# A change to a kernel

A Trainium2 kernel in Tile. Each change is traced through the code before it is run; then its result is given, and at the end why.

## The inputs

From the reference program:

~~~python
kernel_name = 'mk_macaron_d4_jaxref_r8_7e680e'
~~~

The reference program's inputs, by name, type and shape:

~~~text
L0_attn_x: float32 [4, 1024, 128]
L0_attn_Wq: float32 [128, 128]
L0_attn_Wk: float32 [128, 128]
L0_attn_Wv: float32 [128, 128]
L0_attn_Wfc: float32 [128, 128]
L0_ffn_router_w: float32 [8, 128]
L0_ffn_w1: float32 [8, 512, 128]
L0_ffn_b1: float32 [8, 512]
L0_ffn_w2: float32 [8, 128, 512]
L0_ffn_b2: float32 [8, 128]
L1_attn_w_qkv: float32 [128, 384]
L1_attn_w_out: float32 [128, 128]
L1_attn_b_out: float32 [128]
L1_ffn_w_gate: int32 [384, 128]
L1_ffn_w_up: int32 [384, 128]
L1_ffn_w_down: int32 [128, 384]
L2_attn_Wq: float32 [128, 128]
L2_attn_bq: float32 [128]
L2_attn_Wk: float32 [128, 128]
L2_attn_bk: float32 [128]
L2_attn_Wv: float32 [128, 128]
L2_attn_bv: float32 [128]
L2_attn_gamma: float32 []
L2_ffn_router_w: float32 [128, 8]
L2_ffn_router_b: float32 [8]
L2_ffn_w1: float32 [8, 128, 512]
L2_ffn_b1: float32 [8, 512]
L2_ffn_w2: float32 [8, 512, 128]
L2_ffn_b2: float32 [8, 128]
L3_attn_time_maa_x: float32 [128]
L3_attn_time_maa_w: float32 [128]
L3_attn_time_maa_k: float32 [128]
L3_attn_time_maa_v: float32 [128]
L3_attn_time_maa_r: float32 [128]
L3_attn_time_maa_g: float32 [128]
L3_attn_time_maa_w1: float32 [128, 160]
L3_attn_time_maa_w2: float32 [5, 32, 128]
L3_attn_time_decay: float32 [128]
L3_attn_time_decay_w1: float32 [128, 64]
L3_attn_time_decay_w2: float32 [64, 128]
L3_attn_time_faaaa: float32 [16, 8]
L3_attn_W_r: float32 [128, 128]
L3_attn_W_k: float32 [128, 128]
L3_attn_W_v: float32 [128, 128]
L3_attn_W_g: float32 [128, 128]
L3_attn_W_o: float32 [128, 128]
L3_attn_ln_gamma: float32 [128]
L3_attn_ln_beta: float32 [128]
L3_ffn_W_r: float32 [128, 128]
L3_ffn_W_k: float32 [128, 128]
L3_ffn_W_v: float32 [128, 128]
L3_ffn_mu_r: float32 [128]
L3_ffn_mu_k: float32 [128]
~~~

## The kernel

This version passes the check below. Parts that the changes do not touch are left out, as marked.

~~~python
# ... lines 1 to 5 stand in the diff
from concourse import mybir
from concourse._compat import with_exitstack
F32 = mybir.dt.float32
F32R = mybir.dt.float32r
I32 = mybir.dt.int32
BF16 = mybir.dt.bfloat16
AF = mybir.ActivationFunctionType
ALU = mybir.AluOpType
AX = mybir.AxisListType
P = 128
B, S, D = 4, 1024, 128
NH, HD = 16, 8
NE, FC = 8, 4
NT = S // P
HALF = 512
# ... lines 21 to 25 left out
MOE_W = 2 * FC * P + FC + D
HIDC = 3
RING = 4
# ... lines 29 to 34 left out
    for _, a in items:
# ... lines 36 to 41 left out
def _where(items):
    at, out = 0, {}
    for name, a in items:
        shape = np.shape(a)
# ... lines 46 to 54 left out
    c0 = [
        ("ident", np.eye(P, dtype=f)),
        ("mean", np.full((P, P), 1.0 / P, f)),
        ("rev", np.broadcast_to((8 - n8).astype(f), (P, 8))),
        ("below", (p[:, None] < p[None, :]).astype(f)),
        ("ones", np.ones((P, P), f)),
# ... lines 61 to 75 left out
    sin, cos = np.sin(angles).astype(f), np.cos(angles).astype(f)
    sign = np.where(dd < HD // 2, -1.0, 1.0).astype(f)
    c1 = [
        ("cos", cos.T[dd // 2]),
        ("sin", sin.T[dd // 2] * sign[:, None]),
    ]
# ... lines 82 to 84 left out
    h, turned = p // HD, np.arange(2)[None, :, None]
# ... lines 86 to 99 left out
def _packs(i):
    bc = np.broadcast_to
# ... lines 102 to 108 left out
    l0a = [
        ("wqkv", np.concatenate([i["L0_attn_Wq"].T, i["L0_attn_Wk"].T, wv], 1)),
        ("wfc", i["L0_attn_Wfc"].T),
    ]
# ... lines 113 to 118 left out
    turned = [2 * d + 1 if d < HD // 2 else 2 * d - HD for d in range(HD)]
    heads = lambda w, order: w.reshape(P, NH, HD)[..., order].reshape(P, D)
    straight = list(range(HD))
    l1a = [
        ("wq", heads(w[:, :D], straight)),
        ("wqt", heads(w[:, :D], turned)),
        ("wk", heads(w[:, D : 2 * D], straight)),
        ("wkt", heads(w[:, D : 2 * D], turned)),
        ("wv", w[:, 2 * D :]),
# ... lines 128 to 152 left out
    at = np.arange(P)
# ... lines 154 to 167 left out
        ("wo", a["W_o"][turn]),
        ("lng", _col(a["ln_gamma"][turn])),
        ("lnb", _col(a["ln_beta"][turn])),
    ]
    return {
        **_constants(),
# ... lines 174 to 183 stand in the diff
        self.n = 0
    def name(self, s):
# ... lines 186 to 194 stand in the diff
        self.nc.tensor.transpose(out, column.to_broadcast([P, P]), self.c0["ident"])
    def load(self, name, pool=None, tag=None, pieces=1):
        src = self.packs[name]
        n = src.shape[1]
        sb = self.t(pool or self.wpool, [P, n], tag or name, dtype=src.dtype)
        step = n // pieces
        for i in range(pieces):
            c = slice(i * step, n if i == pieces - 1 else (i + 1) * step)
            (self.nc.sync if i % 2 == 0 else self.nc.gpsimd).dma_start(out=sb[:, c], in_=src[:, c])
        parts = {}
        for part, (at, size, shape) in self.where[name].items():
            v = sb[: shape[0], at : at + size]
            if len(shape) == 3:
                v = v.rearrange("p (a b) -> p a b", b=shape[2])
            parts[part] = v
        return parts
    def add_half(self, b, c, o):
        X = self.X[b]
# ... lines 213 to 219 left out
    def scales(self, pool, wp, sq, tag, tiles=NT):
        n = min(P, HALF // tiles)
        var = self.t(pool, [P, tiles, n], "bank")
        for i in range(tiles):
            self.mm(var[:, i, :], sq[:, i * P : (i + 1) * P], self.c0["mean"][:, 0:n])
        var = var[:, :, 0]
        std = self.t(wp, [P, tiles], tag + "std")
        self.nc.scalar.activation(std, var, AF.Sqrt, bias=self.eps_ln)
# ... lines 228 to 230 left out
    def route(self, ps, wp, m, batches, out):
        nc, c0 = self.nc, self.c0
# ... lines 233 to 235 left out
        blocks = blocks_of(gt)
        column = c0["column"][:, 0:blocks]
        one = lambda shape, tag, dtype=F32: self.t(wp, shape, tag, dtype, bufs=1)
        kept = lambda shape, tag, dtype=F32: self.t(wp, shape, tag + mark, dtype, bufs=1)
        bank = lambda shape: self.t(ps, list(shape), "bank")
        rows = self.tc.dram_tile([gt * P, D], F32, name=self.name("rows"))
        L = one([P, gt, NE], "g_l")
        for n, b in enumerate(batches):
            X = self.X[b]
# ... lines 245 to 267 left out
        full = [P, gt, NE]
        small = lambda tag: one([P, gt, 1], tag)
        wide = lambda a: a.to_broadcast(full)
        rev = wide(c0["rev"].unsqueeze(1))
        pick = one([P, 2, gt, NE], "g_pick")
        at = one(full, "g_at")
# ... lines 274 to 289 left out
        flat = taken.rearrange("p e i -> p (e i)")
# ... lines 291 to 293 left out
        tiles = counts[:, 1, :]
        upto = one([P, NE, gt], "g_upto")
        v.tensor_tensor_scan(upto.rearrange("p e i -> p (e i)"), c0["ones"][:, 0 : NE * gt], tiles, 0.0, ALU.mult, ALU.add)
        of = one([P, NE, 1], "g_of")
        v.tensor_reduce(of, tiles.rearrange("p (e i) -> p e i", i=gt), AX.X, ALU.add)
        sq = [P, NE, gt]
        cmp = one(sq, "g_cmp")
        v.tensor_tensor(cmp, of.to_broadcast(sq), c0["full"][:, 0:gt].unsqueeze(1).to_broadcast(sq), ALU.is_gt)
        nb = one([P, NE, 1], "g_nb")
        v.tensor_reduce(nb, cmp, AX.X, ALU.add)
        ends = one([P, NE, 1], "g_ends")
# ... lines 305 to 314 left out
        slot = one([P, 2 * gt, 1], "g_slot", I32)
# ... lines 316 to 320 left out
        lane, col = one([P, 2 * gt, 1], "g_lane"), one([P, 2 * gt, 1], "g_col")
# ... lines 322 to 325 left out
        past = one(sh, "g_past")
# ... lines 327 to 332 left out
        expert = kept([1, blocks, 1], "g_expert", I32)
# ... lines 334 to 338 left out
        v.tensor_scalar(cols[:, :, 0, :], at_col, c0["place"], None, ALU.mult)
        v.tensor_tensor(cols[:, :, 1, :], at_col, c0["tile"][:, 0 : 2 * gt].unsqueeze(2).to_broadcast(sh), ALU.mult)
        yield 3
        held = bank((P, 2, blocks))
        for q in range(2 * gt // 4):
            sh = [P, 4, P]
            lanes = self.t(wp, sh, "g_lanes", BF16)
# ... lines 346 to 356 left out
        source = kept([P, blocks], "g_source", U32)
        v.scalar_tensor_tensor(source, w, 0.0, far, ALU.max, ALU.subtract)
        v.scalar_tensor_tensor(far, w, -0.5, c0[f"spare{len(batches)}"], ALU.is_lt, ALU.mult)
        target = kept([P, blocks], "g_target", U32)
        v.tensor_tensor(target, w, far, ALU.add)
        e = small("g_e")
        v.tensor_tensor(e, m1, m2, ALU.subtract)
        nc.scalar.activation(e, e, AF.Tanh, scale=0.5)
        p1, p2 = (self.t(self.res, [P, gt, 1], tag + mark) for tag in ("g_p1", "g_p2"))
        v.tensor_scalar(p1, e, 0.5, 0.5, ALU.mult, ALU.add)
        v.tensor_scalar(p2, e, -0.5, 0.5, ALU.mult, ALU.add)
# ... lines 368 to 374 stand in the diff
        rows, source, target, expert = (plan[k] for k in ("rows", "source", "target", "expert"))
        res = plan["res"] = self.tc.dram_tile([2 * gt * P + blocks * P, D], F32, name=self.name("res"))
        group = self.name("scatter")
        at = lambda ap: bass.IndirectOffsetOnAxis(ap=ap, axis=0)
# ... lines 379 to 390 stand in the diff
            )
            tp = bank((P, P))
            nc.tensor.transpose(tp, xg, self.c0["ident"])
            x = self.t(wp, [P, P], "e_x", bufs=3)
            (nc.scalar.copy if aside else nc.vector.tensor_copy)(x, tp)
            return k, w, x
# ... lines 397 to 403 left out
        def down(k, w, h):
            o = bank((P, D))
            if aside:
                self.mm(o, self.c0["ones"][0:1, :], w[0:1, MOE_W - D :], stop=False)
# ... lines 408 to 410 left out
                    start=fc == 0 and not aside, stop=fc == FC - 1,
                )
            return k, w, o
        def leave(k, w, o):
            y = self.t(wp, [P, D], "e_y", bufs=6)
            if aside:
# ... lines 417 to 427 stand in the diff
                leave(*held[2])
            following = fetch(k) if k < blocks else None
            held = [following, *[step(*x) if x else None for step, x in zip((up, down), held)]]
            yield 2.6 if k < blocks else 1
    def combine(self, ps, wp, batches, b, plan):
        nc = self.nc
        gt = len(batches) * NT
# ... lines 435 to 438 left out
        for c in range(2):
            y.append(self.t(wp, [P, NT, D], f"c_y{c}", bufs=1))
# ... lines 441 to 453 left out
    def l0_attn(self, ps, wp, m, b):
        nc = self.nc
        v = nc.vector
        X = self.X[b]
        scale = 1.0 / math.sqrt(HD)
        bank = lambda shape=(P, HALF): self.t(ps, list(shape), "bank")
        sq = self.t(wp, [P, S], "sq", bufs=1)
        for h in range(2):
            c = slice(h * HALF, (h + 1) * HALF)
            cen = bank()
            self.mm(cen, self.c0["center"], X[:, c])
            nc.scalar.activation(sq[:, c], cen, AF.Square)
        r = self.scales(ps, wp, sq, "a")
        yield 4
# ... lines 468 to 474 stand in the diff
        qkvs = [projected(i) for i in range(QT)]
        def weighed(n):
            sc = self.t(wp, [P, QT, NH, NH], "sc")
            for j in range(QT):
                qkv = qkvs[QT * n + j]
                q = qkv[:, 0, :].rearrange("p (h d) -> p h d", d=HD)
                k = qkv[:, 1, :].rearrange("p (t d) -> p t d", d=HD)
                sh = [P, NH, NH, HD]
                pr = self.t(wp, sh, "prod")
                v.tensor_tensor(pr, q.unsqueeze(2).to_broadcast(sh), k.unsqueeze(1).to_broadcast(sh), ALU.mult)
                v.tensor_reduce(sc[:, j], pr, AX.X, ALU.add)
                if len(qkvs) < NT:
                    qkvs.append(projected(len(qkvs)))
                yield 4.6
            rows = [P, QT * NH, NH]
            flat = sc.rearrange("p a h t -> p (a h) t")
# ... lines 491 to 496 left out
        def summed(n):
# ... lines 498 to 503 left out
            for j in range(QT):
                values = qkvs[QT * n + j][:, 2, :].rearrange("p (d t) -> p d t", d=HD)
# ... lines 506 to 510 left out
            flat = o.rearrange("p a h d -> p (a h) d")
# ... lines 512 to 526 left out
        last = summed(1)
# ... lines 528 to 533 left out
    def l1_weights(self):
        nc = self.nc
        with self.tc.tile_pool(name="l1int", bufs=1) as ip:
            raw = self.load("l1f", ip)
            out = {}
            for k, r in raw.items():
                out[k] = self.t(self.wpool, [P, HIDC, P], f"l1f_{k}")
                flat = r if len(r.shape) == 2 else r.rearrange("p a b -> p (a b)")
# ... lines 542 to 545 left out
    def l1_ffn(self, ps, wp, m, b):
        nc, c0 = self.nc, self.c0
        X = self.X[b]
        bank = lambda shape=(P, HALF): self.t(ps, list(shape), "bank")
        halves = [slice(h * HALF, (h + 1) * HALF) for h in range(2)]
        sq, xc = self.t(wp, [P, S], "sq", bufs=1), self.t(wp, [P, S], "xc", bufs=1)
        for c in halves:
            cen = bank()
# ... lines 554 to 558 left out
        for hf, c in enumerate(halves):
            bc = bank((P, 4, P))
# ... lines 561 to 563 left out
            xn = self.t(wp, [P, HALF], "xn", bufs=1)
            nc.vector.tensor_tensor(xn, xc[:, c], bc.rearrange("p i t -> p (i t)"), ALU.mult)
            h = self.t(wp, [P, HIDC, HALF], "h", bufs=1)
            for i in range(HIDC):
                g = bank()
                self.mm(g, m["wg"][:, i, :], xn)
                s = self.t(wp, [P, HALF], "s")
                nc.scalar.activation(s, g, AF.Silu)
                u = bank()
                self.mm(u, m["wu"][:, i, :], xn)
                nc.vector.tensor_tensor(h[:, i, :], s, u, ALU.mult)
                yield 2
            o = bank()
            for i in range(HIDC):
                self.mm(o, m["wd"][:, i, :], h[:, i, :], start=i == 0, stop=i == HIDC - 1)
            self.add_half(b, c, o)
            yield 3
    def l1_rings(self, pool):
# ... lines 582 to 588 stand in the diff
            fill.memset(z, 0.0)
        fill.memset(self.ring["one"][0].bitcast(F32), 1.0)
# ... lines 591 to 638 stand in the diff
            vp = bank((P, 4, D))
            for i in range(4):
                self.mm(vp[:, i, :], xn[:, i * P : (i + 1) * P], m["wv"])
            nc.scalar.copy(self.ring["vd"][b % 2][:, 4 * hf : 4 * hf + 4, :], vp)
            yield 2
    def l1_spread(self, n):
        b, g4 = n // 4, n % 4
        for i, to in enumerate(("qz", "kz")):
            rows = self.stacks[b][i][4 * g4 : 4 * g4 + 4].rearrange("h a d s -> (h a d) s")
            self.nc.sync.dma_start(out=self.ring[to][n % RING].bitcast(F32), in_=rows)
    def l1_attn(self, m, c1, f):
        nc = self.nc
        scale = HD ** -0.5
        LEAD = 11
        v = nc.vector
# ... lines 654 to 660 stand in the diff
            enter(self.tc.manual_schedule(engines={PE}))
            two = lambda shape=(P, S): self.t(p1, list(shape), "two")
            qz, kz, tops, (ones,) = (self.ring[tag] for tag in ("qz", "kz", "top", "one"))
            va = [self.t(wp, [P, NT, 4, 32], f"va{i}", bufs=1) for i in range(RING)]
            ons = {}
            def values_of(n):
                b, g4 = n // 4, n % 4
                nc.gpsimd.tensor_copy(
                    va[n % RING][:, :, :, 1 : 1 + HD],
                    self.ring["vd"][b % 2][:, :, 32 * g4 : 32 * g4 + 32].rearrange("p t (h d) -> p t h d", d=HD),
                )
            def greatest(unit, pair, nm):
                n, (c, it, h) = unit // 16, (unit // 8, unit % 8 // 2, unit % 2)
                at = (c % 2 * 4 + it) * P
                s = two((P, 2, HALF))
                for j in range(2):
                    rows = slice(64 * pair + 32 * j, 64 * pair + 32 * j + 32)
# ... lines 678 to 693 left out
            def scores(unit, pair, sh, es):
                n, jt, at = unit // 16, unit % 8, unit // 8 % 2 * HALF
                rows = [slice(32 * g, 32 * g + 32) for g in (2 * pair, 2 * pair + 1)]
# ... lines 697 to 704 left out
            def values(unit, o, es, half):
                n, jt = unit // 16, unit % 8
                c = slice(half * HALF // 2, (half + 1) * HALF // 2)
                for g in range(4):
                    self.mm(
                        o[32 * g : 32 * g + 32, c], va[n % RING][:, jt, g, :], es[g][:, c],
                        start=jt == 0 and half == 0, stop=jt == NT - 1 and half == 1,
                    )
            def normalized(chunk, o):
# ... lines 714 to 733 left out
                if g4 == 3:
# ... lines 735 to 747 left out
                    X = self.X[b]
# ... lines 749 to 769 left out
            def feed(b, hf):
# ... lines 771 to 773 left out
                cen, sq, xc = bank(), one("f_sq"), one("f_xc")
# ... lines 775 to 778 left out
                var = bank((P, 4, P))
                for i in range(4):
                    self.mm(var[:, i, :], sq[:, i * P : (i + 1) * P], self.c0["mean"])
                var = var[:, :, 0]
# ... lines 783 to 786 left out
                bc, xn, hs = bank(), one("f_xn"), []
# ... lines 788 to 803 left out
                for i in range(HIDC):
                    self.mm(o, f["wd"][:, i, :], hs[i], start=i == 0, stop=i == HIDC - 1)
                v.scalar_tensor_tensor(X[:, c], o, 0.25, X[:, c], ALU.mult, ALU.add)
                yield
            def chain(*parts):
                for first, part in parts:
                    while at < first:
                        yield
                    for _ in part:
                        yield
                        yield
# ... lines 815 to 821 stand in the diff
            for n in range(RING):
                values_of(n)
            units = B * 4 * 16
            running, nms, shs, pending, o = [chain(*coming)], {}, {}, None, None
            for k in range(units + LEAD + 1):
                at = k
                first = k if k < units else None
                second = k - LEAD if 0 <= k - LEAD < units else None
                if k % 16 == 2 and RING <= k // 16 + 1 < 4 * B:
                    self.l1_spread(k // 16 + 1)
                    values_of(k // 16 + 1)
                if k == 1:
                    running.append(chain(*late))
# ... lines 835 to 859 left out
        one = lambda shape, tag: self.t(wp, shape, tag, bufs=1)
# ... lines 861 to 876 left out
        nc, c0 = self.nc, self.c0
        v = nc.vector
        bank = lambda shape=(P, HALF): self.t(ps, list(shape), "bank")
        one = lambda tag, shape=(P, HALF): self.t(wp, list(shape), tag, bufs=1)
        cen = bank()
        self.mm(cen, c0["center"], X)
        sq, xc, xn, k = (one(tag) for tag in ("sq", "xc", "xn", "k"))
# ... lines 884 to 887 left out
        bc = bank((P, 4, P))
# ... lines 889 to 899 left out
    def l2_attn(self, ps, wp, m, decay, b):
        nc = self.nc
        v = nc.vector
        X = self.X[b]
        gp, G, grow = decay
        bank = lambda shape=(P, HALF): self.t(ps, list(shape), "bank")
# ... lines 906 to 945 left out
        nc, c0 = self.nc, self.c0
        x = self.X[b][:, h * HALF : (h + 1) * HALF]
        cen = self.t(ps, [P, HALF], "bank")
        self.mm(cen, c0["center"], x)
        sq, xc = self.t(tmp, [P, HALF], "n_sq"), self.t(tmp, [P, HALF], "n_xc")
        nc.scalar.activation(sq, cen, AF.Square)
        nc.scalar.copy(xc, cen)
        var = self.t(ps, [P, 4, P], "bank")
        for i in range(4):
            self.mm(var[:, i, :], sq[:, i * P : (i + 1) * P], c0["mean"])
        var = var[:, :, 0]
        std, r = self.t(tmp, [P, 4], "n_std"), self.t(tmp, [P, 4], "n_r")
        nc.scalar.activation(std, var, AF.Sqrt, bias=self.eps_ln)
        nc.vector.reciprocal(r, std)
        bc = self.t(ps, [P, 4, P], "bank")
        for i in range(4):
            self.spread(bc[:, i, :], r[:, i : i + 1])
        xn = self.t(wp, [P, HALF + 1], "xn", bufs=3)
# ... lines 964 to 981 left out
    def l3_ffn(self, ps, tmp, wp, m, b, h, seen):
        nc = self.nc
        bank = lambda: self.t(ps, [P, HALF], "bank")
        one = lambda tag: self.t(wp, [P, HALF], tag, bufs=1)
        X = self.X[b][:, h * HALF : (h + 1) * HALF]
        xn = seen[h] = self.normed(ps, tmp, wp, b, h, seen[h - 1] if h else None)
# ... lines 988 to 1011 left out
    def together(self, matmuls, after=None):
        order = mybir.DependencyInfo(mybir.DependencyClass.NoSync, mybir.DependencyReason.DATA)
        for out, lhsT, rhs, start, stop in reversed(matmuls):
            i = self.nc.tensor.matmul(out, lhsT, rhs, start=start, stop=stop).ins
            if after is not None:
                self.tc.add_manual_dep(i, after.name, order, reason="side by side")
# ... lines 1018 to 1022 left out
        bank = lambda shape=(P, HALF): self.t(ps, list(shape), "bank")
        one = lambda tag, rows=P, bufs=1: self.t(wp, [rows, HALF], tag, bufs=bufs)
        xn = seen[h] = self.normed(ps, tmp, wp, b, h, seen[h - 1] if h else None)
# ... lines 1026 to 1066 left out
        act(wdec, wdec, AF.Exp, scale=-1.0)
# ... lines 1068 to 1085 left out
        held = []
# ... lines 1087 to 1120 left out
    def l3_finish(self, ps, wp, m, c3, b, h, given):
# ... lines 1122 to 1124 left out
        bank = lambda shape=(P, HALF): self.t(ps, list(shape), "bank")
        X = self.X[b][:, h * HALF : (h + 1) * HALF]
        cen = bank()
        self.mm(cen, c3["gcenter"], y)
        sq, yc = self.t(wp, [P, HALF], "t1", bufs=1), self.t(wp, [P, HALF], "t2", bufs=1)
        act(sq, cen, AF.Square)
        nc.scalar.copy(yc, cen)
        var = bank((P, 4, P))
        for i in range(4):
            self.mm(var[:, i, :], sq[:, i * P : (i + 1) * P], c3["gmean"])
        var = var[:, :, 0:NH]
        std, rs = self.t(wp, [P, 4, NH], "gstd"), self.t(wp, [P, 4, NH], "grs")
        act(std, var, AF.Sqrt, bias=self.eps_gn)
        v.reciprocal(rs, std)
        wide = self.t(wp, [P, 4, HD, NH], "t3", bufs=1)
        nc.scalar.copy(wide, rs.unsqueeze(2).to_broadcast([P, 4, HD, NH]))
        yield 5
        bc = bank((P, 4, P))
        for i in range(4):
            nc.tensor.transpose(bc[:, i, :], wide[:, i].rearrange("p j h -> p (j h)"), self.c0["ident"])
        v.tensor_tensor(yc, yc, bc.rearrange("p i t -> p (i t)"), ALU.mult)
        v.tensor_tensor(yc, yc, g, ALU.mult)
        o = bank()
        self.mm(o, m["olnb"], g, stop=False)
        self.mm(o, m["olng"], yc, start=False)
# ... lines 1150 to 1156 stand in the diff
                enter(self.psum(name, n)) for name, n in (("l3wave", 2), ("l3acc", 1), ("l3tail", 2), ("l3prep", 3))
            )
            tmp, *front = (enter(sb(name, side="right")) for name in ("l3tmp", "l3even", "l3odd"))
            rec, *end = (enter(sb(name)) for name in ("l3rec", "l3ends0", "l3ends1"))
            given, carries, seen = {}, {}, {}
            start = lambda f, *a: lambda: f(*a)
            units = [(b + i, h) for b in range(0, B, 2) for h in range(2) for i in range(2)]
            fronts, recs, ends = ([], []), [], ([], [])
            for b, h in units:
                u = f"{b}{h}"
                mine = given[b, h] = {}
                wp, wend = front[b % 2], end[b % 2]
# ... lines 1169 to 1179 left out
    def lanes(self, *lanes):
        lanes = [list(lane) for lane in lanes]
        clock, active, done = [0.0] * len(lanes), [None] * len(lanes), set()
        while any(lanes) or any(active):
            ready = []
            for n, lane in enumerate(lanes):
                if active[n] is None and lane and done.issuperset(lane[0][1]):
                    name, _, start = lane.pop(0)
                    active[n] = (name, start())
                    clock[n] = max(clock[n], min([clock[o] for o in range(len(lanes)) if o != n and active[o]] or [0]))
                if active[n]:
                    ready.append((clock[n], n))
            _, n = min(ready)
            cost = next(active[n][1], None)
            if cost is None:
                done.add(active[n][0])
                active[n] = None
            else:
                clock[n] += cost
    def macaron(self, name, moe, func, groups, marks, more, late=()):
        weights, (side, main), wp = self.packs[name + "m"], (self.side, self.main), self.fp
        plans = {}
        def plan(n, group):
            return plans.setdefault((n, group), {"mark": marks[n, group]})
        def route(n, group, *after, ps=side):
            return f"route{n}{group[0]}", after, lambda: self.route(ps, wp, moe, group, plan(n, group))
        def experts(n, group):
            names = (f"route{n}{group[0]}",)
            return f"experts{n}{group[0]}", names, lambda: self.experts(main, wp, weights, func, group, plan(n, group))
        def combine(n, group):
            for b in group:
                if (n, b) in late:
                    self.late[b] = plan(n, group)
                    continue
                yield f"combine{n}{b}", (f"experts{n}{group[0]}",), lambda b=b: self.combine(side, wp, group, b, plan(n, group))
# ... lines 1215 to 1246 stand in the diff
        self.macaron("l0", moe, AF.Gelu, groups, marks, more, [(1, B - 1)])
    def layer2(self, moe, m, right, enter, ffn):
        A, Z = (0, 1), (2, 3)
        side, main = self.side, self.main
        decay = self.l2_decay(side, enter(right, "l2d"), m, self.c2)
        early = right.enter_context(ExitStack())
        pf = [enter(early, f"l1f1{i}") for i in range(2)]
        pa = []
        def swap():
            early.close()
            pa.extend(enter(right, f"l2a{i}") for i in range(2))
            yield 0
        def more(route):
            first = lambda b: (f"first{b}", (), ffn(pf[b % 2], (side, main)[b % 2] if b < 2 else side, b))
            attn = lambda b: (f"middle{b}", (f"combine0{b}", "swap"), lambda: self.l2_attn(side, pa[b % 2], m, decay, b))
            return (
                [first(0), first(2), attn(0), attn(2)],
                [first(1), first(3), ("swap", ("first2",), swap), attn(1), attn(3)],
                [
                    route(0, A, "first0", "first1", ps=main), route(0, Z, "first2", "first3"),
                    route(1, A, "middle0", "middle1", "combine01"), route(1, Z, "middle2", "middle3", "combine03"),
                ],
            )
        marks = {(0, A): "_0", (0, Z): "_1", (1, A): "_0", (1, Z): "_1"}
        self.macaron("l2", moe, AF.Relu, ([A, Z], [A, Z]), marks, more)
    def run(self, stages):
        nc = self.nc
        self.X, self.ring, self.rings, self.late, self.stacks = [], {}, ExitStack(), {}, {}
        self.c0 = self.load("c0")
        for b in range(B):
            X = self.t(self.res, [P, S], f"x{b}")
            nc.sync.dma_start(out=X, in_=self.x[:, b * S : (b + 1) * S])
            self.X.append(X)
        self.eps_ln = self.t(self.res, [P, 1], "eps_ln")
        nc.gpsimd.memset(self.eps_ln, LN_EPS)
        self.eps_gn = self.t(self.res, [P, 1], "eps_gn")
        nc.gpsimd.memset(self.eps_gn, GN_EPS)
        needs = {
            "l0": ("l0s", "l0a", "l1f"), "l1_attn": ("l1a", "c1"), "l2": ("l2s", "l2a", "c2"),
            "l3": ("l3f", "l3a", "c3"),
        }
        tags = {"l1a": "attn_w", "l3a": "attn_w", "c1": "attn_c", "c2": "attn_c", "c3": "attn_c"}
        have = {}
        def weights(name):
# ... lines 1291 to 1303 stand in the diff
                    nc.scalar.copy(moe["both"][:, P:], self.centered(moe["rw"], NE))
                    with ExitStack() as right:
                        enter = lambda stack, name, bufs=2, side="right": stack.enter_context(sb(name, bufs, side=side))
                        m = dict(weights(name + "a"))
                        ffn = lambda wp, ps, b: lambda: self.l1_ffn(ps, wp, weights("l1f"), b)
                        if name == "l2":
                            self.c2 = weights("c2")
                        if name == "l0":
                            self.layer0(moe, m, right, enter, ffn, weights("l1a"), weights("c1"))
                        else:
                            self.layer2(moe, m, right, enter, ffn)
            elif name == "l1_attn":
# ... lines 1316 to 1333 left out
        return nc.dram_tensor(name, a.shape, mybir.dt.from_np(a.dtype), kind="ExternalInput").ap()
    x = given("in_x_dram", np.ascontiguousarray(inputs["L0_attn_x"].reshape(B * S, D).T))
    for name, items in _packs(inputs).items():
# ... lines 1337 to 1348 left out
~~~

## The check

Each version is built for the chip and then run in the instruction-level simulator with its race detector on. The run must end, and the outputs must be finite and agree with the reference within bounds. A version can fail by a data race, a semaphore race, a deadlock, NaN or inf, wrong values, a read of memory that it has not written, or a refusal by the build. The simulator fills memory that was never written with NaN and refuses most reads of bytes that still belong to an earlier tile. Tile gives a tile its slot at its first write; tiles of one tag take their slots in the order in which the code first writes them, while other ready work may be reordered; a deadlock over slots is found when the kernel is built. The race detector takes semaphore waits and drains, with what follows from them, as order. Queue order serves between TensorE's matmuls and transposes, except in the row-tile case below; on another engine it does not order a compute instruction's write after an earlier compute instruction's read, whatever the distance. It also counts as data races, when nothing orders them, two engines on one PSUM bank and 32-partition quadrant, reads included; two matmuls from different row tiles of one tiling mode into one bank and quadrant; and two Pool instructions in which different Q7 cores both read or both write the same 16 partitions, the cores being counted from each operand's start partition. A wait on an engine's compute instruction covers its earlier compute instructions. Most reads of SBUF or PSUM bytes last written under another tensor's name are refused, padding included.

## Change 1, to the kernel above

~~~diff
--- before.py
+++ after.py
@@ -1,5 +1,6 @@
 import math
-from contextlib import ExitStack
+from collections import deque
+from contextlib import ExitStack, contextmanager
 import numpy as np
 import concourse.bass as bass
 import concourse.tile as tile
@@ -174,10 +175,216 @@
         "l0m": l0m, "l0s": l0s, "l0a": l0a, "l1f": l1f, "l1a": l1a,
         "l2m": l2m, "l2s": l2s, "l2a": l2a, "l3f": l3f, "l3a": l3a,
     }
+TABLES = {
+    AF.Exp: ("exp",), AF.Gelu: ("gelu",), AF.Sqrt: ("sqrt",), AF.Silu: ("silu",), AF.Sigmoid: ("sigmoid",),
+    AF.Tanh: ("gelu", "exp", "silu", "sigmoid"),
+}
+class Note:
+    __slots__ = (
+        "engine", "play", "reads", "writes", "busy", "lag", "bytes", "tables", "also", "before", "after", "left", "weight",
+        "at", "end", "opens", "uses",
+    )
+class Score:
+    ENGINES = {"tensor": "PE", "vector": "DVE", "scalar": "Activation", "gpsimd": "Pool", "sync": "SP"}
+    class Voice:
+        def __init__(self, score, engine):
+            self.score, self.engine = score, engine
+        def __getattr__(self, op):
+            return lambda *a, **k: self.score.note(self.engine, op, a, k)
+    def __init__(self, tc, bufs):
+        self.tc, self.nc, self.bufs = tc, tc.nc, bufs
+        self.notes, self.tiles, self.history, self.loose = [], {}, {}, None
+        for engine in self.ENGINES:
+            setattr(self, engine, self.Voice(self, engine))
+    def tile(self, t, pool, tag, bufs):
+        self.tiles[t.tensor.name] = ((pool.name, tag), bufs or self.bufs[pool.name], t.space == bass.MemoryType.PSUM)
+    @contextmanager
+    def allow_low_precision(self, why):
+        self.loose = why
+        yield
+        self.loose = None
+    @staticmethod
+    def place(a):
+        pattern, size, name = [list(x) for x in a.ap], mybir.dt.size(a.dtype), a.tensor.name
+        if a.space == bass.MemoryType.DRAM:
+            last = a.offset + sum(step * (n - 1) for step, n in pattern)
+            return name, 0, 1, a.offset * size, (last + 1) * size
+        row, col = divmod(a.offset, pattern[0][0]) if pattern[0][0] else (0, a.offset)
+        last = col + sum(step * (n - 1) for step, n in pattern[1:])
+        return name, row, row + pattern[0][1], col * size, (last + 1) * size
+    @staticmethod
+    def width(a):
+        return math.prod(n for _, n in list(a.ap)[1:])
+    def note(self, engine, op, a, k):
+        flat = [*a, *k.values()]
+        flat += [x.ap for x in flat if isinstance(x, bass.IndirectOffsetOnAxis)]
+        aps = [x for x in flat if isinstance(x, bass.AP)]
+        out = k["out"] if "out" in k else a[0]
+        wrote = [out] + [k[x] for x in ("accum_out",) if x in k]
+        loose, call = self.loose, getattr(getattr(self.nc, engine), op)
+        def play():
+            if loose is None:
+                return call(*a, **k)
+            with self.nc.allow_low_precision(loose):
+                return call(*a, **k)
+        n = max(self.width(x) for x in aps if x.space != bass.MemoryType.DRAM)
+        tables = TABLES.get(k.get("func", a[2] if op == "activation" and len(a) > 2 else None), ())
+        moved = 0
+        if "dma" in op:
+            moved = P * max(self.width(x) for x in aps if x is not out or out.space != bass.MemoryType.DRAM) * 4
+            busy, lag = (1.05, 3.2) if engine == "gpsimd" else (0.45, 2.2)
+        elif engine == "tensor":
+            n, lag = self.width(out), 0.24
+            full = mybir.dt.size(aps[-1].dtype) == 4
+            busy = 0.00087 * n if op == "transpose" else max(0.13, 0.00175 * n) if full else max(0.07, 0.0005 * n)
+        elif engine == "vector":
+            busy, lag = (0.2 + 0.0063 * n if op == "reciprocal" else 0.2 + 0.00104 * n), 0.06
+        elif engine == "scalar":
+            busy, lag = 0.3 + 0.2 * ("accum_out" in k) + max(0.0, 0.0009 * (n - 128)) + 0.1 * (op == "activation"), 0.06
+        else:
+            busy, lag = 0.15 + (0.0026 if "tensor_tensor" in op else 0.001) * n, 0.1
+        return self.add(engine, play, [x for x in aps if all(x is not w for w in wrote)], wrote, busy, lag, moved, tables)
+    def add(self, engine, play, reads, writes, busy, lag, moved=0, tables=(), group=None):
+        note = Note()
+        note.engine, note.play, note.busy, note.lag, note.bytes, note.tables = engine, play, busy, lag, moved, tables
+        note.before, note.after, note.opens, note.uses = {}, [], [], set()
+        for aps, kind in ((reads, "r"), (writes, "w")):
+            for a in aps:
+                name, *box = self.place(a)
+                if name in self.tiles:
+                    note.uses.add(name)
+                past = self.history.setdefault(name, [])
+                for other, was, its, its_group in past:
+                    if (kind == "w" or was == "w") and other is not note and not (group and group == its_group):
+                        if box[0] < its[1] and its[0] < box[1] and box[2] < its[3] and its[2] < box[3]:
+                            note.before[id(other)] = other
+                if kind == "w" and not group:
+                    past[:] = [
+                        x for x in past
+                        if x[0] is note or not (box[0] <= x[2][0] and x[2][1] <= box[1] and box[2] <= x[2][2] and x[2][3] <= box[3])
+                    ]
+                past.append((note, kind, box, group))
+        self.notes.append(note)
+        return note
+    def order(self):
+        notes = self.notes
+        for i, x in enumerate(notes):
+            x.at, x.end = i, None
+        users, turns, free = {}, {}, {}
+        for x in notes:
+            for name in x.uses:
+                if name not in users:
+                    kind, bufs, bank = self.tiles[name]
+                    turns.setdefault((kind, bufs, bank), []).append(name)
+                    if bank:
+                        x.opens.append(name)
+                        free.setdefault(kind, [0.0] * bufs)
+                users.setdefault(name, []).append(x)
+        for (_, bufs, bank), names in turns.items():
+            for one, other in () if bank else zip(names, names[bufs:]):
+                for y in users[one]:
+                    for x in users[other]:
+                        if x.at < y.at:
+                            raise RuntimeError(f"{other} begins before {one} ends")
+                        if id(y) not in x.before:
+                            x.before[id(y)] = y
+        for x in notes:
+            x.left = len(x.before)
+            for y in x.before.values():
+                y.after.append(x)
+        for x in reversed(notes):
+            x.weight = x.busy + x.lag + x.bytes * 3e-6 + max((y.weight for y in x.after), default=0.0)
+        queue = {kind: deque(names) for (kind, _, bank), names in turns.items() if bank}
+        left = {name: len(users[name]) for names in queue.values() for name in names}
+        last = dict.fromkeys(left, 0.0)
+        alone = set()
+        def needs(name):
+            if name in alone:
+                return False
+            seen, stack = set(), list(users[name])
+            while stack:
+                x = stack.pop()
+                if id(x) in seen or x.end is not None:
+                    continue
+                seen.add(id(x))
+                if any(o != name for o in x.opens):
+                    return True
+                stack.extend(x.before.values())
+            alone.add(name)
+            return False
+        def room(x):
+            when = 0.0
+            for name in x.opens:
+                kind = self.tiles[name][0]
+                if not free[kind] or queue[kind][0] != name and needs(name):
+                    return None
+                when = max(when, min(free[kind]))
+            return when
+        clock = dict.fromkeys(self.ENGINES, 0.0)
+        ready = {e: [] for e in self.ENGINES}
+        since = {}
+        wire, table, out = 0.0, None, []
+        def arrive(x):
+            since[id(x)] = max((y.end for y in x.before.values()), default=0.0)
+            ready[x.engine].append(x)
+        for x in notes:
+            if not x.left:
+                arrive(x)
+        while len(out) < len(notes):
+            best = None
+            for e, xs in ready.items():
+                found = []
+                for x in xs:
+                    when = room(x)
+                    if when is not None:
+                        found.append((max(since[id(x)], when), x))
+                if not found:
+                    continue
+                start = max(clock[e], min(t for t, _ in found))
+                if best is None or start < best[0]:
+                    best = start, e, found
+            start, e, found = best
+            now = [x for t, x in found if t <= start + 0.02]
+            x = max(now, key=lambda x: x.weight)
+            if e == "scalar" and x.tables and table not in x.tables:
+                same = [y for y in now if not y.tables or table in y.tables]
+                if same:
+                    y = max(same, key=lambda y: y.weight)
+                    x = y if y.weight > x.weight - 12.0 else x
+            ready[e].remove(x)
+            busy = x.busy
+            if x.tables and table not in x.tables:
+                busy, table = busy + 1.3, x.tables[0]
+            clock[e] = start + busy
+            x.end = start + busy + x.lag
+            if x.bytes:
+                wire = max(wire, start + busy) + x.bytes * 3e-6
+                x.end = wire + x.lag
+            for name in x.opens:
+                kind = self.tiles[name][0]
+                free[kind].remove(min(free[kind]))
+                queue[kind].remove(name)
+            for name in x.uses & left.keys():
+                left[name] -= 1
+                last[name] = max(last[name], x.end)
+                if not left[name]:
+                    free[self.tiles[name][0]].append(last[name])
+            out.append(x)
+            for y in x.after:
+                y.left -= 1
+                if not y.left:
+                    arrive(y)
+        return out
+    def play(self):
+        engines = {getattr(mybir.EngineType, e) for e in self.ENGINES.values()}
+        with self.tc.manual_schedule(engines=engines):
+            for x in self.order():
+                x.play()
 class Macaron:
     def __init__(self, ctx, tc, x, out, packs, where):
         self.tc, self.nc = tc, tc.nc
         self.x, self.out, self.packs, self.where = x, out, packs, where
+        self.bufs, self.score = {"res": 1, "weights": 1}, None
         pool = lambda name, bufs, **k: ctx.enter_context(tc.tile_pool(name=name, bufs=bufs, **k))
         self.res = pool("res", 1)
         self.wpool = pool("weights", 1)
@@ -186,9 +393,24 @@
         self.n += 1
         return f"{s}_{self.n}"
     def t(self, pool, shape, tag, dtype=F32, **k):
-        return pool.tile(shape, dtype, tag=tag, name=self.name(tag), **k)
+        tile = pool.tile(shape, dtype, tag=tag, name=self.name(tag), **k)
+        if self.score:
+            self.score.tile(tile, pool, tag, k.get("bufs"))
+        return tile
     def psum(self, name, bufs):
-        return self.tc.tile_pool(name=self.name(name), bufs=bufs, space=bass.MemoryType.PSUM, reuse_waits="tile")
+        name = self.name(name)
+        self.bufs[name] = bufs
+        return self.tc.tile_pool(name=name, bufs=bufs, space=bass.MemoryType.PSUM, reuse_waits="tile")
+    def sb(self, name, bufs=2, **k):
+        self.bufs[name] = bufs
+        return self.tc.tile_pool(name=name, bufs=bufs, reuse_waits="tile", **k)
+    @contextmanager
+    def scored(self):
+        self.score = self.nc = Score(self.tc, self.bufs)
+        yield
+        self.nc = self.tc.nc
+        self.score.play()
+        self.score = None
     def mm(self, out, lhsT, rhs, start=True, stop=True):
         self.nc.tensor.matmul(out, lhsT, rhs, start=start, stop=stop)
     def spread(self, out, column):
@@ -368,7 +590,7 @@
         out.update(rows=rows, source=source, target=target, expert=expert, p1=p1, p2=p2)
         yield 2
     def experts(self, ps, wp, weights, func, batches, plan):
-        nc = self.nc
+        nc, real = self.nc, self.tc.nc
         gt = len(batches) * NT
         blocks = blocks_of(gt)
         SP = mybir.EngineType.SP
@@ -379,12 +601,17 @@
         bank = lambda shape: self.t(ps, list(shape), "bank")
         aside = func == AF.Gelu
         def fetch(k):
-            e = nc.values_load(
-                expert[0:1, k, :], engines=[SP], min_val=0, max_val=NE - 1,
-                skip_runtime_bounds_check_because="a count of 8 flags, at most 7",
-            )
             w = self.t(wp, [P, MOE_W], "e_w", bufs=5)
-            nc.sync.dma_start(out=w, in_=weights[:, bass.ds(e * MOE_W, MOE_W)])
+            def load():
+                e = real.values_load(
+                    expert[0:1, k, :], engines=[SP], min_val=0, max_val=NE - 1,
+                    skip_runtime_bounds_check_because="a count of 8 flags, at most 7",
+                )
+                return real.sync.dma_start(out=w, in_=weights[:, bass.ds(e * MOE_W, MOE_W)])
+            if self.score:
+                self.score.add("sync", load, [expert[0:1, k, :]], [w], 0.85, 2.2, P * MOE_W * 4)
+            else:
+                load()
             xg = self.t(wp, [P, D], "e_xg", bufs=6)
             nc.gpsimd.indirect_dma_start(
                 out=xg, out_offset=None, in_=rows[:, :], in_offset=at(source[:, k : k + 1])
@@ -417,11 +644,16 @@
                 nc.scalar.copy(y, o)
             else:
                 nc.vector.tensor_tensor(y, o, w[:, MOE_W - D :], ALU.add)
-            ins = nc.gpsimd.indirect_dma_start(
-                out=res[:, :], out_offset=at(target[:, k : k + 1]), in_=y, in_offset=None
-            )
-            self.tc.declare_no_dep(ins.ins, group=group, reason="the slots of a group have rows of their own")
-            self.tc.add_to_no_dep_group(group, ins.ins)
+            def scatter():
+                ins = real.gpsimd.indirect_dma_start(
+                    out=res[:, :], out_offset=at(target[:, k : k + 1]), in_=y, in_offset=None
+                )
+                self.tc.declare_no_dep(ins.ins, group=group, reason="the slots of a group have rows of their own")
+                self.tc.add_to_no_dep_group(group, ins.ins)
+            if self.score:
+                self.score.add("gpsimd", scatter, [y, target[:, k : k + 1]], [res[:, :]], 1.05, 3.2, P * D * 4, group=group)
+            else:
+                scatter()
         held = [None] * 3
         for k in range(blocks + 3):
             if held[2]:
@@ -468,7 +700,7 @@
         def projected(i):
             pq = bank((P, 3 * D))
             self.mm(pq, X[:, i * P : (i + 1) * P], m["wqkvc"])
-            qkv = self.t(wp, [P, 3, D], "qkv", bufs=9)
+            qkv = self.t(wp, [P, 3, D], "qkv", bufs=8)
             nc.scalar.mul(qkv.rearrange("p a b -> p (a b)"), pq, r[:, i : i + 1])
             return qkv
         QT = 4
@@ -582,7 +814,6 @@
         fill = self.nc.gpsimd
         for tag, n, shape, dtype in (
             ("qz", RING, [P, S], F32R), ("kz", RING, [P, S], F32R), ("top", 2, [P, 4, 4, 32], F32), ("one", 1, [P, P], F32R),
-            ("vd", 2, [P, NT, D], F32),
         ):
             self.ring[tag] = [self.t(pool, shape, f"{tag}{i}", dtype) for i in range(n)]
         for z in self.ring["top"]:
@@ -591,48 +822,43 @@
     def l1_prepare(self, ps, tag, wp, m, c1, b):
         nc, c0 = self.nc, self.c0
         v = nc.vector
-        e = v if b == 0 else nc.gpsimd
         bank = lambda shape=(P, HALF): self.t(ps, list(shape), tag)
-        one = lambda tag, bufs=1, dtype=F32: self.t(wp, [P, HALF], tag, dtype, bufs=bufs)
+        wide = lambda tag: self.t(wp, [P, S], tag, bufs=1)
         halves = [slice(h * HALF, (h + 1) * HALF) for h in range(2)]
-        sqs, xcs = [], []
+        sq, xc = wide("sq"), wide("xc")
         for c in halves:
             cen = bank()
             self.mm(cen, c0["center"], self.X[b][:, c])
-            sq, xc = one("p_sq", 2), one("p_xc", 2)
-            nc.scalar.activation(sq, cen, AF.Square)
-            nc.scalar.copy(xc, cen)
-            sqs.append(sq)
-            xcs.append(xc)
+            nc.scalar.activation(sq[:, c], cen, AF.Square)
+            nc.scalar.copy(xc[:, c], cen)
             yield 2
         var = bank((P, NT, HALF // NT))
         for i in range(NT):
-            self.mm(var[:, i, :], sqs[i // 4][:, i % 4 * P : (i % 4 + 1) * P], c0["mean"][:, 0 : HALF // NT])
+            self.mm(var[:, i, :], sq[:, i * P : (i + 1) * P], c0["mean"][:, 0 : HALF // NT])
         std, r = self.t(wp, [P, NT], "p_std"), self.t(wp, [P, NT], "p_r")
         nc.scalar.activation(std, var[:, :, 0], AF.Sqrt, bias=self.eps_ln)
         v.reciprocal(r, std)
         yield 3
         stacks = self.stacks[b] = [self.tc.dram_tile([NH, 4, HD, S], F32, name=self.name("stack")) for _ in range(2)]
         for hf, c in enumerate(halves):
-            bc, xn = bank(), one("p_xn")
+            bc, xn = bank(), self.t(wp, [P, HALF], "xn", bufs=1)
             for i in range(4):
                 self.spread(bc[:, i * P : (i + 1) * P], r[:, 4 * hf + i : 4 * hf + i + 1])
-            v.tensor_tensor(xn, xcs[hf], bc, ALU.mult)
+            v.tensor_tensor(xn, xc[:, c], bc, ALU.mult)
             yield 2
             for stack, w, order in zip(stacks, "qk", ((0, 1, 0, 1), (0, 1, 1, 0))):
-                t1, t2 = one("rot1"), one("rot2")
-                o = bank()
-                self.mm(o, m["w" + w], xn)
-                v.tensor_tensor(t1, c1["cos"][:, c], o, ALU.mult)
-                yield 2
-                o = bank()
-                self.mm(o, m[f"w{w}t"], xn)
-                v.tensor_tensor(t2, c1["sin"][:, c], o, ALU.mult)
-                whole = one("whole")
-                nc.gpsimd.tensor_tensor(whole, t1, t2, ALU.add)
-                parts = [one(f"half{i}", 1, F32R) for i in range(2)]
-                e.tensor_copy(parts[0], whole)
-                e.tensor_tensor(parts[1], whole, parts[0].bitcast(F32), ALU.subtract)
+                turned = self.t(wp, [P, HIDC, HALF], "h", bufs=1)
+                for i, (of, by) in enumerate(((w, "cos"), (w + "t", "sin"))):
+                    o = bank()
+                    self.mm(o, m["w" + of], xn)
+                    v.tensor_tensor(turned[:, i, :], c1[by][:, c], o, ALU.mult)
+                    if i == 0:
+                        yield 2
+                whole = turned[:, 2, :]
+                nc.gpsimd.tensor_tensor(whole, turned[:, 0, :], turned[:, 1, :], ALU.add)
+                parts = [self.t(wp, [P, HALF], "s", F32R, bufs=2) for _ in range(2)]
+                nc.gpsimd.tensor_copy(parts[0], whole)
+                nc.gpsimd.tensor_tensor(parts[1], whole, parts[0].bitcast(F32), ALU.subtract)
                 for at, i in enumerate(order):
                     nc.sync.dma_start(out=stack[:, at, :, c], in_=parts[i].bitcast(F32))
                 yield 2
@@ -654,7 +880,11 @@
         PE = mybir.EngineType.PE
         with ExitStack() as ctx:
             enter = ctx.enter_context
-            wp = enter(self.tc.tile_pool(name="l1a", bufs=2, reuse_waits="tile"))
+            self.l1_rings(enter(self.sb("l1rings", 1, side="right")))
+            prep = enter(self.sb("l1prep", 1, side="right"))
+            for n in range(RING):
+                self.l1_spread(n)
+            wp = enter(self.sb("l1a"))
             p1 = enter(self.psum("l1m", 2))
             p2 = enter(self.psum("l1s", 3))
             pa = enter(self.psum("l1o", 1))
@@ -815,7 +1045,7 @@
                         yield
             at = -1
             late = [(10, part(b, hf)) for part in (combine, feed) for b in self.late for hf in range(2)]
-            coming = [(64 * b - 61, self.l1_prepare(p2, "s", self.prep, m, c1, b)) for b in range(1, B)]
+            coming = [(64 * b - 61, self.l1_prepare(p2, "s", prep, m, c1, b)) for b in range(1, B)]
             for z in va:
                 nc.gpsimd.memset(z, 0.0)
                 nc.gpsimd.memset(z[:, :, :, 0:1], 1.0)
@@ -1150,7 +1380,7 @@
         v.tensor_tensor(X, X, o, ALU.add)
         yield 6
     def layer3(self, f, t, c3):
-        sb = lambda name, bufs=2, **k: self.tc.tile_pool(name=name, bufs=bufs, reuse_waits="tile", **k)
+        sb = self.sb
         with ExitStack() as ctx:
             enter = ctx.enter_context
             wave, accs, tail, prep = (
@@ -1215,32 +1445,26 @@
         every = [(n, group) for n in range(2) for group in groups[n]]
         blocks = [experts(*g) for g in every]
         back = [task for g in every for task in combine(*g)]
-        self.lanes(blocks, back, *more(route))
+        tasks = more(route)
+        if name == "l0":
+            with self.scored():
+                self.lanes(blocks, back, *tasks)
+        else:
+            self.lanes(blocks, back, *tasks)
     def layer0(self, moe, m, right, enter, ffn, l1a, c1):
         m["wqkvc"] = self.centered(m["wqkv"], 3 * D)
-        early = right.enter_context(ExitStack())
-        pa, pf = enter(early, "l0a"), enter(right, "l1f0", side="left")
-        side, main = self.side, self.main
-        def swap():
-            early.close()
-            self.l1_rings(enter(self.rings, "l1rings", 1))
-            self.prep = enter(self.rings, "l1prep", 1)
-            yield 0
-        def fill():
-            for n in range(RING):
-                self.l1_spread(n)
-            yield 0
+        spare = enter(self.rings, "l1vd", 1)
+        self.ring["vd"] = [self.t(spare, [P, NT, D], f"vd{i}") for i in range(2)]
+        pa, pf = enter(right, "l0a"), enter(right, "l1f0", side="left")
+        side = self.side
         def more(route):
             attn = lambda b, *after: (f"middle{b}", after, lambda: self.l0_attn(side, pa, m, b))
             last = lambda b: (f"last{b}", (f"combine1{b}",), ffn(pf, side, b))
+            prepare = ("prepare", ("last0",), lambda: self.l1_prepare(side, "bank", pf, l1a, c1, 0))
             return (
-                [
-                    route(0, (0,), ps=main), route(0, (1,)), route(0, (2, 3)),
-                    *[attn(b, f"combine0{b}") for b in range(B)], ("swap", (), swap),
-                    ("prepare", ("last0",), lambda: self.l1_prepare(side, "bank", self.prep, l1a, c1, 0)),
-                ],
+                [route(0, (0,)), route(0, (1,)), route(0, (2, 3)), *[attn(b, f"combine0{b}") for b in range(B)]],
                 [route(1, (b,), f"middle{b}") for b in range(B)],
-                [*[last(b) for b in range(B - 1)], ("fill", ("prepare",), fill)],
+                [last(0), prepare, *[last(b) for b in range(1, B - 1)]],
             )
         groups = [(0,), (1,), (2, 3)], [(b,) for b in range(B)]
         marks = {(n, g): f"_{n}{g[0]}" for n in range(2) for g in groups[n]}
@@ -1291,13 +1515,17 @@
             if name not in have:
                 have[name] = self.l1_weights() if name == "l1f" else self.load(name, tag=tags.get(name))
             return have[name]
-        sb = lambda name, bufs=2, **k: self.tc.tile_pool(name=name, bufs=bufs, reuse_waits="tile", **k)
+        sb = self.sb
         for n, name in enumerate(stages):
             for s in stages[n : n + 2]:
                 for w in needs[s]:
                     weights(w)
             if name in ("l0", "l2"):
-                with self.psum("main", 4) as self.main, self.psum("side", 4) as self.side, sb(name + "moe") as self.fp:
+                with ExitStack() as banks, sb(name + "moe") as self.fp:
+                    if name == "l0":
+                        self.main = self.side = banks.enter_context(self.psum("banks", 8))
+                    else:
+                        self.main, self.side = (banks.enter_context(self.psum(n, 4)) for n in ("main", "side"))
                     moe = dict(weights(name + "s"))
                     moe["both"] = self.t(self.res, [P, P + NE], "both", bufs=2)
                     nc.vector.tensor_copy(moe["both"][:, 0:P], self.c0["center"])
~~~

### Trace

1. Hunks in order.
- Imports.
- `Score`: records instructions as notes, reorders them, and replays them under `manual_schedule` on five engines.
- `self.bufs`, `t`, `psum`, `sb`, `scored`: register every tile with its pool, tag and bufs.
- `experts`: `load` and `scatter` become closures added as notes.
- `qkv` bufs 9 to 8.
- `l1_rings`: `vd` removed.
- `l1_prepare`: tags `sq`, `xc`, `xn`, `h` (bufs 1) and `s` (F32R, bufs 2) replace `p_sq`, `p_xc`, `p_xn`, `rot1`, `rot2`, `whole`, `half0/1`; the split runs on GpSimd for every batch.
- `l1_attn`: creates `l1rings`, `l1prep`, calls `l1_spread` for n = 0..3; `coming` uses `prep`.
- `layer3`, `run`: `sb = self.sb`.
- `macaron`: l0 lanes run inside `scored()`.
- `layer0`: `vd` in pool `l1vd`; `swap` and `fill` removed; `prepare` runs in `pf` after `last0`.
- `run`: l0 has one PSUM pool `banks` of 8.

2. `qkv` with 8 slots. Is a ninth tile needed while eight are live? `qkvs` starts with 4 tiles, and `if len(qkvs) < NT` appends up to 8. Eight tiles per batch use eight slots. The `attn` tasks share one lane, so batch b+1 is recorded after batch b ends. `zip(names, names[8:])` pairs tile i of batch b with tile i of batch b+1, and the `begins before` error cannot fire.

3. Recording. Can a SBUF tag raise `begins before`? The test needs every user of a later tile recorded after every user of the tile `bufs` places earlier.
- `last(0)`, `prepare`, `last(1)`, `last(2)` form one lane on `pf`, so `sq`, `xc`, `xn`, `h`, `s` are used task by task.
- In `prepare`, `turned` for q ends with the subtract that reads `whole`; `turned` for k is written after that.
- `s`: q takes two tiles, which four DMAs read; k's two tiles are first written after those DMAs.
- `e_w`, 5 slots: tile k is written on trip k and, in l0, last read by `down` on trip k+2, before `fetch(k+3)`. At most three are live.
- Routes now sit in two lanes and share the `g_*` tags with bufs 1. `route(1,(0,))` waits for `middle0`, which follows `route(0,(2,3))` in the first lane, so no two routes interleave.
- `res` is registered with bufs 1, while `g_p1`, `g_p2` carry a mark unique per group.
- The `c_y` tiles belong to the single `back` lane.

4. Dependencies in the reordered stream. Tile tracks accesses in replay order, so a missing edge would change results.
- `note` takes `k["out"]` or `a[0]` as written, plus `accum_out`; every printed call fits.
- An in-place call such as `activation(e, e, ...)` is listed as a write only, and a write is ordered against earlier reads and writes alike.
- Accumulating matmuls write overlapping boxes, so `down`'s chain keeps `start=True` first.
- The index operands enter through `flat += [x.ap for x in flat if isinstance(x, bass.IndirectOffsetOnAxis)]`.
- `load` reads `expert[0:1, k, :]` and writes `w`; the weights are a DRAM input.
- Scatters of one group skip each other, as the passing `declare_no_dep` allows. They never prune history, so `combine`'s read of `res`, which has no group, follows all of them.
- DRAM boxes are byte ranges from first to last element, which over-cover strided stacks and only add edges.

5. Separate matmul groups in one bank. `self.mm(var[:, i, :], ...)` writes disjoint columns, so notes may reorder. The Trainium skill, "PSUM — Partial Sum Buffer", states that a first matmul clears the written-bits of the bank but not the data. Each of these has `start=True, stop=True`, so any order leaves the same values. How the matmuls accumulate into `held = bank((P, 2, blocks))` lies in lines 346 to 356, left out.

6. PSUM slots under a fixed order. Can the replay deadlock? `free[kind]` starts with 8 entries; a tile takes one at its first note and returns it after its last user. So at every point of the replay at most 8 bank tiles are open. `room` lets a tile jump the queue only when `needs(name)` is false, that is when all its unfinished ancestors open no other bank. The queue head needs only tiles recorded earlier, plus those opened during its life, which the recorded order held within 4 + 4. A tile that jumped always drains and returns its slot. `best` therefore stays defined. For SBUF tags, each user of the later tile is placed after each user of the earlier one, so the slot is free in replay order. Tile's own slot choice under `manual_schedule` is not printed.

7. Two engines on one bank. Tile inserts waits from the replayed accesses; each `bank` tile is padded to one bank, and its readers on ScalarE and VectorE are serialized per tensor as before. `down` uses a 1-row matmul and then full ones into `o`, unchanged, and their order is kept by step 4.

8. `l1_prepare` in `prep`, batches 1 to 3, under a manual order for TensorE only.
- `wide("sq")` is one tile written in halves, read by 8 matmuls with `sq[:, i*P:(i+1)*P]`, i = 0..7, columns 0 to 1023.
- `xc[:, c]` matches the old `xcs[hf]`.
- `turned[:, 0]` holds the cos term, `turned[:, 1]` the term from `wqt`/`wkt` times sin, `turned[:, 2]` the sum. All three are written before they are read, under one name.
- `bufs=2` is explicit for `s`, so both parts are live in a pool of bufs 1.
- The k matmul writes PSUM only; its VectorE multiply waits for GpSimd's reads of the q `turned`, which need nothing later from TensorE. No cycle forms.

9. GpSimd neighbours. The add, copy and subtract run back to back, all on 128 partitions starting at 0, so each core keeps its own 16 partitions. All operands are in SBUF. The read of `parts[0]` is a tracked dependency. The F32R write has the same dtype and size as before; `s` shares 2 KiB slots with `l1_ffn`'s F32 tile. Batch 0's F32R copy is no longer on VectorE; the split into high part and remainder stays exact either way.

10. Moved rings. `l1_spread(n)` for n = 0..3 reads `stacks[0]`, rows h = 0..15, written in full by `prepare` for both halves during l0. The DRAM tiles are created at recording time and written at replay. `vd[0]` is written by `prepare` and read by `values_of(0..3)`; `l1vd` lives on `self.rings`. `top` and `one` are filled in `l1_rings`, now called first in `l1_attn`.

11. Pools and space. `l1vd` is entered on the right before `l0a`, and `l0a` closes first with `right`. `l1rings` and `l1prep` open above `l1vd` and close with `ctx`. In l0, `l0a` now stays open to the end, but 36.5 KiB of rings and the old `prep` pool leave, 8 KiB of `vd` come earlier and `qkv` drops 1.5 KiB. The new `prep` holds 4 + 4 + 2 + 6 + 4 = 20 KiB, the old one 4 + 4 + 2 + 2 + 2 + 2 + 4 = 20 KiB. The total cannot be formed. PSUM stays at 8 banks, and `banks` closes after `play`. `self.main` and `self.side` are the same pool, so dropping `ps=main` changes nothing.

12. Weighing. No printed line yields a certain fault. Possible ones, in order met: a recording error in unprinted route or combine code, lack of SBUF space in l0, a slot deadlock under the fixed order. The riskiest new access is the reordered read of `res` after grouped scatters, closed by `if kind == "w" and not group` together with the group test. The forecast is a pass.

Verdict before the run: it passes the check (chance of passing: 60 in 100).

### Result

The version deadlocked.

~~~text
DeadlockException: Deadlock detected!
Tile attn_c_2174_8403 (needed by I-8404, InstDMACopy from kernel.py::425) is waiting for a slot of tag 'attn_c' of pool 'weights' (bufs=1); all of that tag's slots are held by attn_c_15_93.
Tile attn_w_5197_19040 (needed by I-19041, InstDMACopy from kernel.py::425) is waiting for a slot of tag 'attn_w' of pool 'weights' (bufs=1); all of that tag's slots are held by attn_w_14_91.
Tile bank_314_414 (needed by I-2298, InstMatmult from kernel.py::227) is waiting for a slot of tag 'bank' of pool 'banks_16' (bufs=8); all of that tag's slots are held by bank_150_250, bank_151_251, bank_152_252, bank_285_385, bank_286_386, bank_287_387, bank_312_412, bank_313_413.
If the tiles on a line above must be live at the same time, raise bufs= for their tag or give some of them another tag.
  line 1573, in kernel: nc, arrays = _build(inputs)
  line 1568, in _build: with tile.TileContext(nc) as tc:
~~~

## Trying a fix

The third line of the message is the root: `bank_314_414`, needed by I-2298, finds all 8 slots of `banks_16` held. The `attn_w` and `attn_c` loads wait behind `l1a` and `c1`, whose users come later. `order` sets `x.opens.append(name)` only on the first recorded user of a bank tile, and `room` gates only that note. Matmuls such as `self.mm(var[:, i, :], ...)` write disjoint columns, so `add` gives them no edge; column 1 may be replayed before column 0, taking a real slot that `free` has not yet counted. `needs` also misses a bank reached through such a column. Which tiles did so is likely, not shown. Every other user must follow the opener. An edge in `order` supplies this for all bank tiles and corrects `needs` too.

~~~diff
--- before.py
+++ after.py
@@ -280,4 +280,6 @@
                         x.opens.append(name)
                         free.setdefault(kind, [0.0] * bufs)
+                elif self.tiles[name][2]:
+                    x.before[id(users[name][0])] = users[name][0]
                 users.setdefault(name, []).append(x)
         for (_, bufs, bank), names in turns.items():
~~~

The note carrying `opens` now precedes every other use of its tile, so the 8 entries of `free` bound the real open tiles in replay order. New edges follow recorded order and form no cycle, and no space is added. The stricter gate could leave `best` as None if eight open tiles need a ninth. Accumulation groups in left-out route lines, races or values that the deadlock hid remain possible. A pass is somewhat likelier than not. Chance of passing: 66 in 100.

The patched version passed the check.

The run confirms that an edge from the opening note to every other user of its bank tile ends the deadlock; it was simulated, not run on a chip. The patch cures the fault for the check but adds more order than needed: a later column block may no longer be replayed first and take the slot itself. Charging whichever user comes first, in the `room` and `free` bookkeeping, would keep that freedom. The cause called likely which tiles ran ahead, and the run does not show it.

## Why change 1 failed

The deciding rule is the check's own: Tile gives a tile its slot at its first write, here the first in replay order, whichever note was recorded first. `manual_schedule` then holds TensorE to that order, so a matmul that waits for a slot also holds back the matmuls that likely would have freed one. Before the change l0 ran under no fixed order and no slot count of the kernel's own; Tile alone ordered the ready work and gave out the slots.

On a chip. The build stops while the instructions are being ordered, so no program exists and nothing reaches a chip.

The trace in hindsight. Step 6 went wrong: "a tile takes one at its first note and returns it after its last user. So at every point of the replay at most 8 bank tiles are open." It assumed that the first note recorded is also the first note replayed. Its sentence that `needs(name)` is false only when "all its unfinished ancestors open no other bank" rests on the same assumption: an ancestor that writes a later column block has an empty `opens`, yet may be the note that takes the slot. Step 5 had already stated the opposite for such tiles: "writes disjoint columns, so notes may reorder", but examined only the written-bits and values.

The printed code showed the gap: `opens` is filled before any reordering, and `room` returns 0.0 for a note with empty `opens`. The bound of 8 therefore held for `free`, not for Tile's slots. Step 12 listed a slot deadlock only as the third possibility and named the read of `res` as the riskiest access. The patched version makes the assumption of step 6 true by keeping the recorded opener first.

To carry over. When a change reorders instructions under a fixed schedule and counts pool slots itself, check that the slot is charged to whichever write of a tile is emitted first after reordering. In a recorder that compares byte boxes, as `add` does here, writes of disjoint column blocks give each other no edge, so unless other dependencies or an added edge order them, the recorded first write need not come first.
